# A change to a kernel

A Trainium2 kernel in raw Bass. Each change is traced through the code before it is run; then its result is given, and at the end why.

## The inputs

From the reference program:

~~~python
kernel_name = 'mk_macaron_d2_jaxref_r8_f82ae6'
~~~

The reference program's inputs, by name, type and shape:

~~~text
L0_attn_x: float32 [8, 512, 128]
L0_attn_q_w1: float32 [128, 128]
L0_attn_q_b1: float32 [128]
L0_attn_q_w2: float32 [128, 128]
L0_attn_q_b2: float32 [128]
L0_attn_k_w1: float32 [128, 128]
L0_attn_k_b1: float32 [128]
L0_attn_k_w2: float32 [128, 128]
L0_attn_k_b2: float32 [128]
L0_attn_v_w: float32 [128, 128]
L0_attn_v_b: float32 [128]
L0_attn_g_w: float32 [128, 128]
L0_attn_g_b: float32 [128]
L0_attn_p_w: float32 [128, 128]
L0_attn_p_b: float32 [128]
L0_ffn_gate_w: float32 [128, 24]
L0_ffn_gate_b: float32 [24]
L0_ffn_w1: float32 [24, 128, 512]
L0_ffn_b1: float32 [24, 512]
L0_ffn_w2: float32 [24, 512, 128]
L0_ffn_b2: float32 [24, 128]
L1_attn_wq: float32 [128, 128]
L1_attn_wk: float32 [128, 128]
L1_attn_wv: float32 [128, 128]
L1_ffn_router_w: float32 [128, 8]
L1_ffn_router_b: float32 [8]
L1_ffn_sw1: float32 [128, 256]
L1_ffn_sb1: float32 [256]
L1_ffn_sw2: float32 [256, 128]
L1_ffn_sb2: float32 [128]
L1_ffn_rw1: float32 [8, 128, 256]
L1_ffn_rb1: float32 [8, 256]
L1_ffn_rw2: float32 [8, 256, 128]
L1_ffn_rb2: float32 [8, 128]
~~~

## The kernel

This version passes the check below. Parts that the changes do not touch are left out, as marked.

~~~python
from collections import defaultdict, namedtuple
from contextlib import ExitStack
import concourse.bass as bass
import numpy as np
from concourse import mybir
F32 = mybir.dt.float32
F16 = mybir.dt.float16
I32 = mybir.dt.int32
ALU = mybir.AluOpType
ACT = mybir.ActivationFunctionType
AX = mybir.AxisListType
VECTOR, SYNC = mybir.EngineType.DVE, mybir.EngineType.SP
P = 128
D = 128
BATCHES, SEQ = 8, 512
STREAMS = 2
SB = BATCHES // STREAMS
BT = SEQ // P
# ... lines 19 to 24 left out
HEAD_DIM = D // HEADS
HEAD_SCALE = HEAD_DIM ** -0.5
ATTN_SCALE = D ** -0.5
SEL_VALUE = 4.0
LOW_ROW = 32
class Layer:
    def __init__(self, name, experts, hidden, teams):
        self.name, self.E, self.H, self.teams = name, experts, hidden, teams
        self.chunks = hidden // P
        self.members, self.nt = SB // teams, NT // teams
        pairs = self.nt * P * TOP_K
        bound = (pairs - experts) // P + experts
        self.tiles = -(-bound // BT) * BT
        self.unit = SEQ // hidden
        self.units = self.tiles // self.unit
        self.groups = self.tiles // BT
        self.block = hidden + P // 2 + self.chunks
    def team(self, b):
        return b // self.members
    def batches(self, team):
        return range(team * self.members, (team + 1) * self.members)
# ... lines 46 to 52 stand in the diff
ROUNDS = len(LAYER)
MATS = ["q1", "k1", "v", "g", "q2", "k2", "p", "wq", "wq_swap", "wk", "wk_swap", "wv"]
def columns(widths):
    at, out = 0, {}
    for name, n in widths:
        out[name] = (at, at + n)
        at += n
    return out, at
WCOL, WCOLS = columns([(m, D) for m in MATS] + [
    ("gate_w0", L0.E), ("gate_w1", L1.E), ("gate_b0", L0.E), ("gate_b1", L1.E),
    ("sw1", L1.H), ("sw2", L1.chunks * D), ("q_b1", 1), ("k_b1", 1), ("v_b", 1), ("g_b", 1), ("sb1", L1.chunks)])
BCOL, BCOLS = columns([("b2_0", D), ("b2_1", D), ("q_b2", D), ("k_b2", D), ("p_b", D), ("sb2", D)])
CCOL, CCOLS = columns([("ident", P), ("heads", D), ("causal", P), ("cos", SEQ), ("sin", SEQ),
                       ("carry0", L0.E * L0.nt), ("carry1", L1.E * L1.nt), ("rev0", L0.E), ("rev1", L1.E), ("iota", 1), ("one", 1)])
HCOL, HCOLS = columns([("ident", P), ("before", P), ("ones", P)])
FILLER = "filler"
URGENT = "urgent"
GPSIMD_IDLE = "gpsimd idle"
PASS_TIME = 0.0535
# ... lines 72 to 82 left out
        self.at, self.before, self.landings = {}, {}, {None: 0}
# ... lines 84 to 92 left out
def interleave(streams):
# ... lines 94 to 97 left out
    while parts:
        able = [p for p in parts if not p.children and due(p) <= now]
        urgent = [p for p in able if p.filler_since is None]
# ... lines 101 to 116 left out
        if told is FILLER:
            p.filler_since = now
        elif told is URGENT:
            p.filler_since = None
        elif told is GPSIMD_IDLE:
            p.wants_gpsimd = True
        elif isinstance(told, list):
            p.children = len(told)
            parts += [Part(steps, p.ready + n * BATCH_STAGGER, p) for n, steps in enumerate(told)]
# ... lines 126 to 132 left out
BANKS = {"turn_a": 1, "turn_g": 1, "turn_x": 1, "score": 1, "shared1": 2, "shared2": 1, "r_rank": 1, "r_send": 1, "l1": 1, "la_qk": 2, "la_vg": 2,
         "la_second": 2, "la_heads": 1, "la_mix": 2, "la_out": 1, "ca_q": 2, "ca_k": 2, "ca_v": 1, "ca_score": 1, "ca_flip": 1,
         "ca_out": 1}
class Plan:
    def __init__(self):
# ... lines 138 to 140 left out
        self.fetched, self.turned, self.second, self.blocks, self.hid, self.y = Pool(3), Pool(2), Pool(5), Pool(5), Pool(3), Pool(2)
        interleave([self.stream(0), self.stream(1), self.prepare()])
        self.last_gated, self.last_normed = ({(ev.s, ev.p, LAYER[ev.p].team(ev.i)): ev.i for ev in self.order if ev.kind == kind}
                                             for kind in ("score", "norm_g"))
        self.gathers = defaultdict(list)
        for ev in self.order:
            if ev.kind == "gather":
                self.gathers[ev.s, ev.p, LAYER[ev.p - 1].team(ev.i)].append(ev.i)
    def add(self, *ev):
        ev = Ev(*ev)
        self.order.append(ev)
        for j in range(BANKS.get(ev.kind, 0)):
            self.banks.take((ev, j))
        for j in range(BANKS.get(ev.kind, 0)):
            if ev.kind != "r_rank":
                self.banks.give((ev, j))
        return ev
    def claim(self, pool, *users, wait=0.5, landings=1):
        while len(pool.free) < len(users):
            yield 0, wait
# ... lines 161 to 168 stand in the diff
        norm, turn = Ev("norm_" + role, s, p, b), Ev("turn_" + role, s, p, b)
        if role == "a":
            yield from self.claim(self.xn, norm)
        self.add(*norm)
        self.norms.take(norm)
        self.norms.give(norm)
        yield 0, 6.0
        yield from self.claim(self.xt, turn)
        self.add(*turn)
        if role == "a":
            self.xn.give(norm)
        yield 0.9, 3.0
    def gate(self, s, p, b):
        layer = LAYER[p]
        yield from self.normed("g", s, p, b)
        self.add("score", s, p, b)
        if layer is L1:
            self.add("shared1", s, p, b)
# ... lines 187 to 253 left out
    def route(self, s, p, team):
        layer, user = LAYER[p], Ev("set", s, p, SB)
        if layer is L0:
# ... lines 257 to 259 left out
        yield 0, (1.0 if layer is L0 else 4.0)
# ... lines 261 to 271 left out
        if layer is L0:
            self.sets.give(user)
        yield 0, 2.5, INDIRECT_TIME * TOP_K * layer.nt
# ... lines 275 to 279 left out
    def bring(self, s, p, unit):
        ev = self.add("bring", s, p, unit)
        self.blocks.take(ev)
        self.second.take(ev, LAYER[p].unit)
    def first(self, s, p, unit):
        ev = self.add("l1", s, p, unit)
# ... lines 286 to 288 left out
    def then(self, s, p, unit):
# ... lines 290 to 295 left out
        self.hid.give(Ev("l1", s, p, unit))
        self.blocks.give(Ev("bring", s, p, unit))
        self.second.give(Ev("bring", s, p, unit))
    def y_store(self, s, p, g):
        ev = self.add("ystore", s, p, g)
# ... lines 301 to 303 left out
    def experts(self, s, p, team):
# ... lines 305 to 308 left out
        groups, named, brought, ready, full = list(layer.rows(team)), units[0], units[0], [], []
# ... lines 310 to 317 left out
        def bring_ahead(unit, spare):
            nonlocal brought, named
            while brought <= min(unit, units[-1]) and min(len(self.blocks.free), len(self.second.free)) > spare:
                if brought == named:
                    self.add("regs", s, p, group_of(brought))
# ... lines 323 to 334 left out
                if ready:
                    yield from finish(ready.pop(0))
                else:
                    yield 0, 0.3
                fetch_ahead(unit, 0)
                turn_ahead(unit)
                bring_ahead(unit, 0)
            fetch_ahead(unit + 2 * BT // layer.unit, 0)
            turn_ahead(unit + BT // layer.unit // 2)
            self.first(s, p, unit)
            ready.append(unit)
            stored, last = len(full), unit == units[-1]
            while len(ready) > (0 if last else HIDDEN_AHEAD):
                yield from finish(ready.pop(0))
            while full and (stored or last):
                self.y_store(s, p, full.pop(0))
                stored -= 1
            bring_ahead(unit + WEIGHTS_AHEAD, 0)
            yield pe_time, pe_time
    def stream(self, s):
        yield 0, STREAM_DELAY * s
        for p in range(ROUNDS):
            if LAYER[p].teams > 1:
                break
            yield from self.round(s, p, 0)
        yield [self.team(s, p, team) for team in range(LAYER[p].teams)]
    def round(self, s, p, team):
        yield [self.batch(s, p, b) for b in LAYER[p].batches(team)]
        yield from self.route(s, p, team)
        yield from self.experts(s, p, team)
        yield URGENT
        yield 0, 3.0
    def team(self, s, p, team):
        layer = LAYER[p]
        for later in range(p, ROUNDS):
            yield from self.round(s, later, team)
        yield [self.batch(s, ROUNDS, b) for b in layer.batches(team)]
class Signal:
    def __init__(self, sem, order, raises, s=None, layer=None):
        self.sem, self.value, self.raises = sem, {}, raises
        total = 0
        for ev in order:
            if ev.kind in raises and (s is None or ev.s == s) and (ev.kind != "r_send" or layer in (None, LAYER[ev.p])):
                self.value[ev] = total
                total += raises[ev.kind]
    def after(self, ev, j=None):
        n = self.raises[ev.kind] if j is None else j + 1
# ... lines 382 to 384 left out
        self.do, self.passed = engine, {}
    def wait_ge(self, signal, value):
        if self.passed.get(signal, 0) < value:
            self.passed[signal] = value
            self.do.wait_ge(signal.sem, value)
class Landing:
    def __init__(self, sem, pool):
        self.sem, self.pool = sem, pool
# ... lines 393 to 396 left out
def tiles(ap, n=BT):
# ... lines 398 to 400 left out
def macaron_program(nc, x_in, w_in, bias_in, const_in, half_in, blocks_0, w2_0, blocks_1, w2_1, x_out):
    with ExitStack() as ctx:
# ... lines 403 to 408 left out
        def slots(name, n, shape=(SEQ,), dt=F32):
            mem = sb(name, [P, n, *shape], dt)
            return [mem[:, i] for i in range(n)]
        x_res = [sb(f"x_res{s}", [P, NT, D], F32) for s in range(STREAMS)]
        weights = sb("weights", [P, WCOLS], F32)
        const = sb("const", [P, CCOLS], F32)
        half = sb("half", [P, HCOLS], F16)
        bias = sb("bias", [P, BCOLS], F16)
        blocks = {layer: sb(f"blocks_{layer.name}", [P, layer.E * layer.block], F32) for layer in (L0, L1)}
        expert_block = slots("expert_block", plan.blocks.n, (max(l.block * l.unit for l in (L0, L1)),))
        slot_index = [sb(f"slot_index{s}", [P, TOP_K, NT], I32) for s in range(STREAMS)]
        share = [sb(f"share{s}", [P, TOP_K, NT], F32) for s in range(STREAMS)]
        tile_expert = [sb(f"tile_expert{s}", [1, 2, MAX_TILES], I32) for s in range(STREAMS)]
        xn_mem, xt_mem = slots("xn", plan.xn.n), slots("xt", plan.xt.n)
        set_mem = slots("set", 2, (6, SEQ))
        rows_mem = slots("rows_sent", STREAMS * SB)
        score_mem = slots("scores", STREAMS, (L0.E * NT,))
        got_mem = slots("got", plan.got.n)
# ... lines 427 to 433 stand in the diff
        rows_dram = [[nc.dram_tensor(f"rows{s}_{n}", [(L1.tiles if n else L0.tiles) * P, D], F32, kind="Internal").ap()
                      for n in range(L1.teams)] for s in range(STREAMS)]
        y_dram = {layer: [[nc.dram_tensor(f"y_{layer.name}{s}_{n}", [layer.tiles * P, D], F32, kind="Internal").ap()
                           for n in range(layer.teams)] for s in range(STREAMS)] for layer in (L0, L1)}
        heads_dram = [nc.dram_tensor(f"heads{i}", [HEADS, D, SEQ // HEADS], F32, kind="Internal").ap() for i in range(BATCHES)]
        def wcol(name):
            return weights[:, WCOL[name][0]:WCOL[name][1]]
        def bcol(name):
            return bias[:, BCOL[name][0]:BCOL[name][1]]
        def ccol(name):
            return const[:, CCOL[name][0]:CCOL[name][1]]
        def hcol(name):
            return half[:, HCOL[name][0]:HCOL[name][1]]
        def block_of(layer, e):
            return block_parts(blocks[layer][:, e * layer.block:(e + 1) * layer.block], layer.H)
        first_select = block_of(L0, 0)[1]
        def x_view(ap, s, b):
            return ap[s * SB + b].rearrange("(t p) d -> p t d", p=P)
        def x_of(ev):
            return x_res[ev.s][:, BT * ev.i:BT * ev.i + BT, :]
        def bank_of(ev, j=0):
# ... lines 455 to 462 left out
        def route_parts(ev, layer, team):
            n, nt, by_token = layer.E * layer.nt, layer.nt, "p (t e) -> p t e"
            if layer is L0:
                wide, _ = set_of(ev, SB)
                wide, marks = [w[:, 0:n] for w in wide[0:3]], wide[3].bitcast(F16)
            else:
                mem = route_wide[ev.s * layer.teams + team]
                wide, marks = [mem[:, n * k:n * k + n] for k in range(3)], mem[:, 3 * n:].bitcast(F16)
            small = route_small[layer][ev.s * layer.teams + team]
            S = score_mem[ev.s][:, team * n:(team + 1) * n].rearrange(by_token, t=nt)
            O = [wide[k].rearrange(by_token, t=nt) for k in range(TOP_K)]
            return n, nt, S, O, wide[2], (marks[:, 0:n], marks[:, n:2 * n], marks[:, 2 * n:2 * n + layer.E]), small[:, 0, :], small[:, 1, :]
        def dram_rows(memory, ev):
            team, g = divmod(ev.i, LAYER[ev.p].groups)
            return memory[ev.s][team][g * BT * P:(g + 1) * BT * P]
        def team_before(ev, team):
            return LAYER[ev.p - 1].team(LAYER[ev.p].batches(team)[0])
        def signal(name, s=None, layer=None, **raises):
            return Signal(ctx.enter_context(nc.semaphore(name)), order, raises, s, layer)
        def signals(name, layer=None, **raises):
            return [signal(f"{name}{s}", s, layer, **raises) for s in range(STREAMS)]
        def landing(name, pool):
            return [Landing(ctx.enter_context(nc.semaphore(f"{name}{i}")), pool) for i in range(pool.n)]
        class Loaded:
            def __init__(self, name):
                self.sem = ctx.enter_context(nc.semaphore(name))
# ... lines 489 to 495 stand in the diff
        fetch_landed = landing("fetch_landed", plan.fetched)
        second_landed = landing("second_landed", plan.second)
        y_stored = landing("y_stored", plan.y)
        got_landed = landing("got_landed", plan.got)
        heads_moved = [[Loaded(f"heads_moved{s}_{b}") for b in range(SB)] for s in range(STREAMS)]
        turned = signals("turned", turn_a=1, turn_g=1)
        rows_turned = signals("rows_turned", turn_x=1)
        scored = signals("scored", score=1)
        shared_hidden = signals("shared_hidden", shared1=2)
        shared_out = signals("shared_out", shared2=1)
        ranked = signals("ranked", r_rank=1, r_send=1)
        attn_made = signals("attn_made", la_qk=2, la_vg=2, la_second=2, la_heads=1, la_mix=2, la_out=1, ca_q=2, ca_k=2, ca_v=1,
                            ca_score=1, ca_flip=1, ca_out=1)
        hidden_made = signals("hidden_made", l1=1)
        expert_out = signals("expert_out", l2=1)
        xt_done = signals("xt_done", turn_a=1, turn_g=1)
        rows_copied = signals("rows_copied", turn_x=1)
        shared_gelu = signals("shared_gelu", shared1=2)
        route_exp = signals("route_exp", L0, r_soft=1, r_send=1)
# ... lines 515 to 517 left out
        hidden_gelu = signals("hidden_gelu", l1=1)
# ... lines 519 to 522 left out
        bias_split = signal("bias_split", bias=1)
        exp_asked = signals("exp_asked", L0, r_soft=1, r_send=1)
# ... lines 525 to 539 left out
        step = Loaded("vector_step")
        zero_made = signal("zero_made", zero=1)
        def bank_read(ev, j):
# ... lines 543 to 557 left out
            if kind == "l1":
# ... lines 559 to 587 left out
        def set_read(user):
            _, s, p, b = user
# ... lines 590 to 598 left out
        def xt_read(turn):
            _, s, p, b = turn
            if turn.kind == "turn_g":
                return shared_hidden[s].after(Ev("shared1", s, p, b)) if LAYER[p] is L1 else scored[s].after(Ev("score", s, p, b))
# ... lines 603 to 605 left out
        def tensor_program():
# ... lines 607 to 619 left out
            def turn_rows(ev):
                rows, bk = Ev("fetch", *ev[1:]), bank_of(ev)
                slot = plan.fetched.at[rows]
                t.wait_ge(*fetch_landed[slot].after(rows))
# ... lines 624 to 627 left out
            def selects_loaded():
                t.wait_ge(*bias_split.after(Ev("bias", 0, 0, 0)))
                t.wait_ge(blocks_loaded[L0], 16)
            def score(ev):
# ... lines 632 to 636 left out
                for i, at in enumerate(spans(BT)):
                    m = t.do.matmul(bk[:, E * i:E * i + E], xt[:, at], wcol("gate_w0" if layer is L0 else "gate_w1"), start=True, stop=True)
                m.then_inc(scored[ev.s].sem, 1)
            def shared1(ev):
                xt = xt_of("g", ev)
                for c, at in enumerate(spans(L1.chunks)):
# ... lines 643 to 645 left out
            def shared2(ev):
                bk, hidden = bank_of(ev), set_of(ev, ev.i)[0][0:L1.chunks]
# ... lines 648 to 650 left out
                for at in spans(BT):
                    t.do.matmul(bk[:, at], first_select, bcol("sb2"), start=True, stop=False)
                    for c, cols in enumerate(spans(L1.chunks)):
                        m = t.do.matmul(bk[:, at], hidden[c][:, at], wcol("sw2")[:, cols], start=False, stop=(c == L1.chunks - 1))
                m.then_inc(shared_out[ev.s].sem, 1)
            def rank(ev):
                layer = LAYER[ev.p]
                n, _, _, _, _, (mark, carry, lastc), _, _ = route_parts(ev, layer, ev.i)
# ... lines 659 to 666 left out
            def name_experts(ev):
                layer = LAYER[ev.p]
                bk, ej = bank_of(ev), route_small[layer][ev.s * layer.teams + ev.i][:, 0, 0:1]
# ... lines 670 to 672 left out
            def linear_first(ev, mats):
# ... lines 674 to 676 left out
                for j, mat in enumerate(mats):
                    bank_free(ev, j)
                    t.do.matmul(bank_of(ev, j)[:, :], wcol(mat), xt, start=True, stop=True).then_inc(attn_made[ev.s].sem, 1)
            def linear_second(ev):
                hidden = set_of(ev, ev.i)[0][0:2]
                selects_loaded()
                for j, (mat, b2) in enumerate((("q2", "q_b2"), ("k2", "k_b2"))):
# ... lines 684 to 690 left out
            def linear_heads(ev):
                (_, _, _, _, qs, ks), _ = set_of(ev, ev.i)
# ... lines 693 to 695 left out
                for i, at in enumerate(spans(BT)):
                    m = t.do.matmul(bk[:, 0:D], ks[:, at], qs[:, at], start=(i == 0), stop=(i == BT - 1))
                m.then_inc(attn_made[ev.s].sem, 1)
            def linear_mix(ev):
                (mix, _, v, _, _, _), _ = set_of(ev, ev.i)
                t.wait_ge(*masked[ev.s].after(Ev("la_heads", *ev[1:])))
                bank_free(ev, 1)
                t.do.matmul(bank_of(ev, 1)[:, 0:1], mix[:, 0:D], ccol("one"), start=True, stop=True).then_inc(attn_made[ev.s].sem, 1)
                t.wait_ge(*attn_gelu[ev.s].after(Ev("la_vg", *ev[1:]), 0))
                bank_free(ev, 0)
                t.do.matmul(bank_of(ev, 0)[:, :], mix[:, 0:D], v, start=True, stop=True).then_inc(attn_made[ev.s].sem, 1)
# ... lines 707 to 721 left out
            def causal_score(ev):
                b, i = divmod(ev.i, BT)
                (q, _, k, _, _, _), _ = set_of(ev, b)
# ... lines 725 to 736 left out
            def causal_out(ev):
                b, i = divmod(ev.i, BT)
                (_, _, _, _, v, flipped), _ = set_of(ev, b)
# ... lines 740 to 742 left out
                for j, at in enumerate(spans(i + 1)):
                    m = t.do.matmul(bk[:, 0:D], flipped[:, at], v[:, at], start=(j == 0), stop=(j == i))
                m.then_inc(attn_made[ev.s].sem, 1)
            def layer1(ev):
                layer = LAYER[ev.p]
                H, C = layer.H, layer.chunks
                first = ev.i * layer.unit
                rows, bring = Ev("turn_x", ev.s, ev.p, first // BT), Ev("bring", *ev[1:])
                X = tiles(turned_mem[plan.turned.at[rows]])
                blk, hb = expert_block[plan.blocks.at[bring]], bank_of(ev)
                t.wait_ge(*rows_copied[ev.s].after(rows))
                t.wait_ge(*block_copied[ev.s].after(bring))
                bank_free(ev)
                for j in range(layer.unit):
                    w1 = block_parts(blk[:, j * layer.block:(j + 1) * layer.block], H)[0]
                    for c, at in enumerate(spans(C)):
# ... lines 759 to 761 left out
            def layer2(ev):
                layer = LAYER[ev.p]
                H, C = layer.H, layer.chunks
                first = ev.i * layer.unit
                l1, bring, group = Ev("l1", *ev[1:]), Ev("bring", *ev[1:]), Ev("out", ev.s, ev.p, first // BT)
                blk, second = expert_block[plan.blocks.at[bring]], second_mem[plan.second.at[bring]]
                hid, ob = hid_mem[plan.hid.at[l1]], bank_of(group)
                t.wait_ge(*hidden_gelu[ev.s].after(l1))
# ... lines 770 to 772 left out
                for j in range(layer.unit):
                    out = ob[:, D * ((first + j) % BT):D * ((first + j) % BT) + D]
                    select = block_parts(blk[:, j * layer.block:(j + 1) * layer.block], H)[1]
                    t.do.matmul(out, select, bcol("b2_0" if layer is L0 else "b2_1"), start=True, stop=False)
# ... lines 777 to 780 left out
            for ev in order:
# ... lines 782 to 820 left out
                elif kind == "l1":
# ... lines 822 to 824 left out
        def scalar_program():
# ... lines 826 to 833 left out
            def copy_rows(ev):
# ... lines 835 to 837 left out
                if old:
                    last = (old.i + 1) * BT // LAYER[old.p].unit - 1
                    a.wait_ge(*hidden_made[old.s].after(Ev("l1", old.s, old.p, last)))
                else:
                    a.wait_ge(*bias_split.after(Ev("bias", 0, 0, 0)))
                a.do.activation(turned_mem[slot], bank_of(ev)[:, :], ACT.Copy).then_inc(rows_copied[ev.s].sem, 1)
            def shared1(ev):
# ... lines 845 to 847 left out
                for c in range(L1.chunks):
                    a.wait_ge(*shared_hidden[ev.s].after(ev, c))
                    g = a.do.activation(set_of(ev, ev.i)[0][c], bank_of(ev, c)[:, :], ACT.Gelu, bias=wcol("sb1")[:, c:c + 1])
                    g.then_inc(shared_gelu[ev.s].sem, 1)
            def route_softmax(ev):
                n = L1.E * L1.nt
# ... lines 854 to 856 left out
            def route_gap(ev):
                gap = route_small[L0][ev.s][:, 0, L0.nt:2 * L0.nt]
                a.wait_ge(*exp_asked[ev.s].after(ev))
                a.do.activation(gap, gap, ACT.Exp).then_inc(route_exp[ev.s].sem, 1)
            def linear_first(ev, first, biases):
                before_set(a, ev, ev.i)
                for j, b1 in enumerate(biases):
                    a.wait_ge(*attn_made[ev.s].after(ev, j))
                    g = a.do.activation(set_of(ev, ev.i)[0][first + j], bank_of(ev, j)[:, :], ACT.Gelu, bias=wcol(b1))
                    g.then_inc(attn_gelu[ev.s].sem, 1)
            def linear_soft(ev):
                mags = set_of(ev, ev.i)[0][0:2]
                for j, mag in enumerate(mags):
# ... lines 870 to 872 left out
                for j, mag in enumerate(mags):
                    a.wait_ge(*attn_exp[ev.s].after(ev, j))
                    a.do.activation(mag, mag, ACT.Ln, bias=ccol("one")).then_inc(attn_exp[ev.s].sem, 1)
# ... lines 876 to 879 left out
            def causal_exp(ev):
# ... lines 881 to 886 left out
                e = a.do.activation(probs[:, 0:n], bank_of(ev)[:, 0:n], ACT.Exp, bias=small[:, 4 * i + 1:4 * i + 2], scale=ATTN_SCALE,
# ... lines 888 to 896 left out
            def hidden(ev):
                layer = LAYER[ev.p]
                H, C = layer.H, layer.chunks
                blk = expert_block[plan.blocks.at[Ev("bring", *ev[1:])]]
                hid, hb = hid_mem[plan.hid.at[ev]], bank_of(ev)
                a.wait_ge(*hidden_made[ev.s].after(ev))
                old = plan.hid.before[ev]
                if old:
                    a.wait_ge(*expert_out[old.s].after(Ev("l2", *old[1:])))
                for j in range(layer.unit):
                    b1 = block_parts(blk[:, j * layer.block:(j + 1) * layer.block], H)[2]
                    for c in range(C):
                        at = slice(j * H + c * P, j * H + c * P + P)
                        m = a.do.activation(hid[:, at], hb[:, at], ACT.Gelu, bias=b1[:, c:c + 1])
                m.then_inc(hidden_gelu[ev.s].sem, 1)
            def copy_y(ev):
                layer = LAYER[ev.p]
                ob = bank_of(Ev("out", *ev[1:]))
                a.wait_ge(*expert_out[ev.s].after(Ev("l2", ev.s, ev.p, (ev.i + 1) * BT // layer.unit - 1)))
                old = plan.y.before[ev]
# ... lines 917 to 924 stand in the diff
                if kind == "turn_a":
                    copy_turned(ev, "a")
                elif kind == "turn_g":
                    copy_turned(ev, "g")
                elif kind == "turn_x":
                    copy_rows(ev)
                elif kind == "shared1":
                    shared1(ev)
                elif kind == "r_soft":
                    route_softmax(ev)
                elif kind == "r_send" and LAYER[ev.p] is L0:
                    route_gap(ev)
                elif kind == "la_qk":
                    linear_first(ev, 0, ("q_b1", "k_b1"))
                elif kind == "la_vg":
                    linear_first(ev, 2, ("v_b", "g_b"))
                elif kind == "la_soft":
                    linear_soft(ev)
# ... lines 943 to 948 left out
                elif kind == "l1":
# ... lines 950 to 952 left out
        def vector_program():
# ... lines 954 to 959 left out
            def x_current(ev):
                old = x_written(ev)
                if old is None:
# ... lines 963 to 965 left out
            def split_biases(ev):
                raw, high = turned_mem, y_mem[1].bitcast(F16)
                v.do.memset(bias[:, :], 0.0)
# ... lines 969 to 974 left out
                for lo, hi in pieces:
                    v.do.tensor_copy(bias[0:LOW_ROW, lo:hi], high[0:LOW_ROW, lo:hi])
                    m = v.do.scalar_tensor_tensor(bias[low, lo:hi], raw[lo // SEQ][low, 0:hi - lo], 1 / SEL_VALUE, high[low, lo:hi],
                                                  ALU.mult, ALU.subtract)
                m.then_inc(bias_split.sem, 1)
            def norm(ev):
# ... lines 981 to 995 left out
                for _ in range(NEWTON_STEPS):
# ... lines 997 to 1005 left out
                for i in range(BT):
                    m = v.do.tensor_scalar(xn[:, D * i:D * i + D], x[:, BT * ev.i + i, :], mean_var[:, 2 * i:2 * i + 1], rstd[:, i:i + 1],
                                           ALU.subtract, ALU.mult)
                m.then_inc(norm_done[ev.s].sem, 1)
            def score(ev):
                layer = LAYER[ev.p]
                E = layer.E
                out = score_mem[ev.s][:, E * BT * ev.i:E * BT * (ev.i + 1)].rearrange("p (t e) -> p t e", t=BT)
                gate_b = wcol("gate_b0" if layer is L0 else "gate_b1")
# ... lines 1015 to 1017 left out
                m = v.do.tensor_tensor(out, bank_of(ev)[:, 0:BT * E].rearrange("p (t e) -> p t e", t=BT),
                                       gate_b.unsqueeze(1).to_broadcast([P, BT, E]), ALU.add)
                m.then_inc(scores_done[ev.s].sem, 1)
            def shared2(ev):
                v.wait_ge(*shared_out[ev.s].after(ev))
                x_current(ev)
                m = v.do.scalar_tensor_tensor(x_of(ev), tiles(bank_of(ev)[:, :]), 0.5, x_of(ev), ALU.mult, ALU.add)
                m.then_inc(x_done[ev.s].sem, 1)
            def route_softmax(ev):
                _, nt, S, _, _, _, sm, _ = route_parts(ev, L1, ev.i)
                top, total = sm[:, 0:nt], sm[:, nt:2 * nt]
# ... lines 1029 to 1031 left out
                m = v.do.tensor_tensor(S, S, top.unsqueeze(2).to_broadcast([P, nt, L1.E]), ALU.subtract)
# ... lines 1033 to 1036 left out
                then(v.do.tensor_tensor(S, S, total.unsqueeze(2).to_broadcast([P, nt, L1.E]), ALU.mult))
            def route_top(ev):
                layer, (team, k) = LAYER[ev.p], divmod(ev.i, TOP_K)
                E = layer.E
                n, nt, S, O, tmp, _, sm, _ = route_parts(ev, layer, team)
                value, pick = sm[:, (2 + k) * nt:(3 + k) * nt], sm[:, 4 * nt:5 * nt]
                rev = ccol("rev0" if layer is L0 else "rev1").unsqueeze(1).to_broadcast([P, nt, E])
                T = tmp.rearrange("p (t e) -> p t e", t=nt)
                if k == 0:
                    v.wait_ge(*scores_done[ev.s].after(Ev("score", ev.s, ev.p, plan.last_gated[ev.s, ev.p, team])))
                    v.wait_ge(const_loaded, 16)
                    if layer is L0:
# ... lines 1049 to 1052 left out
                then(v.do.tensor_tensor(T, S, value.unsqueeze(2).to_broadcast([P, nt, E]), ALU.is_equal))
                then(v.do.tensor_tensor(T, T, rev, ALU.mult))
                then(v.do.tensor_reduce(pick, T, AX.X, ALU.max))
                then(v.do.tensor_tensor(O[k], rev, pick.unsqueeze(2).to_broadcast([P, nt, E]), ALU.is_equal))
                if k == 0:
                    then(v.do.scalar_tensor_tensor(S, O[k], -3e38, S, ALU.mult, ALU.add))
            def route_rank(ev):
                E = LAYER[ev.p].E
                n, nt, _, O, tmp, (mark, carry, lastc), _, _ = route_parts(ev, LAYER[ev.p], ev.i)
                starts = ccol("carry0" if LAYER[ev.p] is L0 else "carry1")
# ... lines 1063 to 1065 left out
                m = v.do.tensor_copy(lastc, tmp.rearrange("p (e t) -> p e t", e=E)[:, :, nt - 1])
                m.then_inc(counted[ev.s].sem, 1)
            def route_slot(ev):
                layer = LAYER[ev.p]
                E = layer.E
                n, nt, _, O, tmp, _, sm, sm2 = route_parts(ev, layer, ev.i)
                ranks, bk = Ev("r_rank", *ev[1:]), bank_of(Ev("r_rank", *ev[1:]))
                pick = sm[:, 4 * nt:5 * nt]
# ... lines 1074 to 1083 left out
                m = v.do.tensor_tensor(tmp.rearrange("p (e t) -> p e t", e=E), bk[:, 0:n].rearrange("p (e t) -> p e t", e=E),
                                       base.unsqueeze(2).to_broadcast([P, E, nt]), ALU.add)
# ... lines 1086 to 1088 left out
                for k in range(TOP_K):
                    then(v.do.tensor_tensor(O[k], O[k], Rt, ALU.mult))
                    then(v.do.tensor_reduce(pick, O[k], AX.X, ALU.add))
                    m = v.do.tensor_copy(slot_index[ev.s][:, k, nt * ev.i:nt * ev.i + nt], pick)
# ... lines 1093 to 1095 left out
            def route_send(ev):
                layer = LAYER[ev.p]
                _, nt, _, _, _, _, sm, sm2 = route_parts(ev, layer, ev.i)
                E, bk, ej = layer.E, bank_of(ev), sm[:, 0:1]
                need, end, pick = sm2[:, E:2 * E], sm2[:, 2 * E:3 * E], sm[:, 4 * nt:5 * nt]
                value = [sm[:, 2 * nt:3 * nt], sm[:, 3 * nt:4 * nt]]
# ... lines 1102 to 1110 left out
                names = tile_expert[ev.s][0:1, :, layer.tiles * ev.i:layer.tiles * (ev.i + 1)]
                v.do.tensor_scalar(names[:, 0, :], bk[0:1, 0:layer.tiles], float(layer.block), None, ALU.mult)
                m = v.do.tensor_scalar(names[:, 1, :], bk[0:1, 0:layer.tiles], 1.0, None, ALU.mult)
                m.then_inc(experts_named[ev.s].sem, 1)
                S = share[ev.s][:, :, nt * ev.i:nt * ev.i + nt]
                if layer is L0:
                    gap = sm[:, nt:2 * nt]
# ... lines 1118 to 1127 left out
            def load_places(ev):
                layer = LAYER[ev.p]
                team = ev.i // layer.groups
                n = min(LOAD_GROUPS * BT, layer.tiles * (team + 1) - BT * ev.i)
                v.wait_ge(*experts_named[ev.s].after(Ev("r_send", ev.s, ev.p, team)))
                _, regs = nc.values_load_multi_w_load_instructions(
                    tile_expert[ev.s][0:1, 0, BT * ev.i:BT * ev.i + n], engines=[VECTOR], min_val=0, max_val=(layer.E - 1) * layer.block,
                    skip_runtime_bounds_check_because="the counts keep them in range")
                return {BT * ev.i + i: r for i, r in enumerate(regs)}
            def bring_block(ev, place):
                layer = LAYER[ev.p]
                blk = expert_block[plan.blocks.at[ev]]
                v.wait_ge(blocks_loaded[layer], 16)
                old = plan.blocks.before[ev]
                if old:
                    v.wait_ge(*expert_out[old.s].after(Ev("l2", *old[1:])))
                for j in range(layer.unit):
                    m = v.do.tensor_copy(blk[:, j * layer.block:(j + 1) * layer.block],
                                         blocks[layer][:, bass.ds(place[ev.i * layer.unit + j], layer.block)])
                m.then_inc(block_copied[ev.s].sem, 1)
            def add_experts(ev):
# ... lines 1149 to 1151 left out
                for pair in range(2):
                    user = got(ev, pair)
                    rows = got_mem[plan.got.at[user]]
                    v.wait_ge(*got_landed[plan.got.at[user]].after(user))
                    for k in range(TOP_K):
                        for i in range(2):
                            t, col = BT * ev.i + 2 * pair + i, D * (2 * i + k)
                            m = v.do.scalar_tensor_tensor(x[:, t, :], rows[:, col:col + D], S[:, k, t:t + 1], x[:, t, :], ALU.mult, ALU.add)
# ... lines 1160 to 1162 left out
            def linear_second(ev):
                mem, _ = set_of(ev, ev.i)
# ... lines 1165 to 1170 left out
            def linear_soft(ev):
                mem, _ = set_of(ev, ev.i)
# ... lines 1173 to 1175 left out
            def linear_heads(ev):
# ... lines 1177 to 1180 left out
                v.do.tensor_tensor(mix[:, 0:D], bank_of(ev)[:, 0:D], ccol("heads"), ALU.mult).then_inc(masked[ev.s].sem, 1)
            def linear_mix(ev):
                (_, o, vt, gt, _, _), small = set_of(ev, ev.i)
                z1, z2 = small[:, 0:1], small[:, 1:2]
                v.wait_ge(*attn_made[ev.s].after(ev, 0))
                v.do.tensor_scalar(z1, bank_of(ev, 1)[:, 0:1], float(D), None, ALU.add).then_inc(mixed[ev.s].sem, 1)
# ... lines 1187 to 1196 left out
            def linear_out(ev):
                v.wait_ge(*attn_made[ev.s].after(ev))
                x_current(ev)
                v.do.tensor_tensor(x_of(ev), tiles(bank_of(ev)[:, :]), x_of(ev), ALU.add).then_inc(x_done[ev.s].sem, 1)
            def causal_rope(ev, at):
                mem, _ = set_of(ev, ev.i)
# ... lines 1203 to 1205 left out
                for j, (out, table) in enumerate(((a, "cos"), (c, "sin"))):
# ... lines 1207 to 1223 left out
            def causal_out(ev):
# ... lines 1225 to 1228 left out
                m = v.do.scalar_tensor_tensor(xi, bank_of(ev)[:, 0:D], small[:, 4 * i + 3:4 * i + 4], xi, ALU.mult, ALU.add)
                m.then_inc(x_done[ev.s].sem, 1)
            place = {}
            for ev in order:
                kind = ev.kind
                if kind == "bias":
# ... lines 1235 to 1251 left out
                elif kind == "regs":
# ... lines 1253 to 1262 left out
                    linear_heads(ev)
                elif kind == "la_mix":
                    linear_mix(ev)
                elif kind == "la_out":
                    linear_out(ev)
                elif kind in ("ca_q", "ca_k"):
                    causal_rope(ev, 0 if kind == "ca_q" else 2)
                elif kind == "ca_score":
                    causal_top(ev)
                elif kind == "ca_flip":
                    causal_inverse(ev)
                elif kind == "ca_out":
                    causal_out(ev)
        def gpsimd_program():
            g = Lane(nc.gpsimd)
            def zero(ev):
                if ev.s == 0:
                    g.do.memset(y_mem[0], 0.0).then_inc(zero_made.sem, 1)
            def scatter(ev):
# ... lines 1282 to 1290 stand in the diff
                for b in LAYER[ev.p].batches(ev.i):
                    rows = rows_mem[SB * s + b]
                    for i in range(BT):
                        for k in range(TOP_K):
                            at = bass.IndirectOffsetOnAxis(ap=slot_index[s][:, k, BT * b + i:BT * b + i + 1], axis=0)
                            d = g.do.indirect_dma_start(rows_dram[s][ev.i], at, rows[:, D * i:D * i + D], None)
                            d.then_inc(scattered[s][b].sem, 16)
            def gather(ev):
                s = ev.s
                layer = LAYER[ev.p - 1]
                for n in reversed(layer.rows(layer.team(ev.i))):
                    stored = Ev("ystore", s, ev.p - 1, n)
                    g.wait_ge(*y_stored[plan.y.at[stored]].after(stored))
                for pair in range(2):
                    user = got(ev, pair)
                    slot = plan.got.at[user]
                    old = plan.got.before[user]
                    if old:
                        g.wait_ge(*x_done[old.s].after(Ev("add", old.s, old.p, old.i // 2), old.i % 2))
                    for i in range(2):
                        for k in range(TOP_K):
                            t, col = BT * ev.i + 2 * pair + i, D * (2 * i + k)
                            at = bass.IndirectOffsetOnAxis(ap=slot_index[s][:, k, t:t + 1], axis=0)
                            d = g.do.indirect_dma_start(got_mem[slot][:, col:col + D], None, y_dram[layer][s][layer.team(ev.i)], at)
                            d.then_inc(got_landed[slot].sem, 16)
            for ev in order:
                kind = ev.kind
                if kind == "zero":
                    zero(ev)
                elif kind == "r_send":
                    scatter(ev)
                elif kind == "gather":
                    gather(ev)
        def sync_program():
            y = Lane(nc.sync)
            def load_inputs():
                for b in range(SB):
                    y.do.dma_start(x_res[0][:, BT * b:BT * b + BT, :], x_view(x_in, 0, b)).then_inc(x_loaded[0][b].sem, 16)
# ... lines 1329 to 1348 stand in the diff
                n = min(LOAD_GROUPS * BT, layer.tiles * (team + 1) - BT * ev.i)
                y.wait_ge(*experts_named[ev.s].after(Ev("r_send", ev.s, ev.p, team)))
                _, regs = nc.values_load_multi_w_load_instructions(
                    tile_expert[ev.s][0:1, 1, BT * ev.i:BT * ev.i + n], engines=[SYNC], min_val=0, max_val=layer.E - 1,
                    skip_runtime_bounds_check_because="the counts keep them in range")
                return {BT * ev.i + i: r for i, r in enumerate(regs)}
            def bring_second(ev, expert):
                layer = LAYER[ev.p]
                H, slot = layer.H, plan.second.at[ev]
                w2 = (w2_0 if layer is L0 else w2_1).rearrange("e p h -> p e h")
                old = plan.second.before[ev]
                if old:
                    y.wait_ge(*expert_out[old.s].after(Ev("l2", *old[1:])))
                for j in range(layer.unit):
                    dst = second_mem[slot][:, j * H:(j + 1) * H].unsqueeze(1)
                    y.do.dma_start(dst, w2[:, bass.ds(expert[ev.i * layer.unit + j], 1)]).then_inc(second_landed[slot].sem, 16)
            def fetch(ev):
                slot = plan.fetched.at[ev]
                for b in reversed(LAYER[ev.p].batches(ev.i // LAYER[ev.p].groups)):
# ... lines 1368 to 1371 left out
                src = dram_rows(rows_dram, ev).rearrange("(t p) d -> p t d", p=P)
                y.do.dma_start(tiles(fetched_mem[slot]), src).then_inc(fetch_landed[slot].sem, 16)
            def store_y(ev):
# ... lines 1375 to 1377 left out
                if ev.p and LAYER[ev.p - 1] is layer:
                    for b in reversed(plan.gathers[ev.s, ev.p, ev.i // layer.groups]):
                        for pair in range(2):
                            user = Ev("got", ev.s, ev.p, 2 * b + pair)
                            y.wait_ge(*got_landed[plan.got.at[user]].after(user))
                dst = dram_rows(y_dram[layer], ev).rearrange("(t p) d -> p t d", p=P)
                y.do.dma_start(dst, tiles(y_mem[slot])).then_inc(y_stored[slot].sem, 16)
            def move_heads(ev):
                (_, o, _, _, merged, _), _ = set_of(ev, ev.i)
                moved = heads_moved[ev.s][ev.i]
                hd = heads_dram[ev.s * SB + ev.i]
                y.wait_ge(*gated[ev.s].after(ev))
                y.do.dma_start(hd.rearrange("c p a -> p c a"), o.rearrange("p (c a) -> p c a", c=HEADS)).then_inc(moved.sem, 16)
                y.wait_ge(moved, 16)
                y.do.dma_start(merged, hd.rearrange("c (n h) a -> (c n) (h a)", h=HEADS)).then_inc(moved.sem, 16)
            def store(ev):
                y.wait_ge(*x_done[ev.s].after(x_written(ev)))
                y.do.dma_start(x_view(x_out, ev.s, ev.i), x_of(ev)).then_inc(x_stored.sem, 16)
            load_inputs()
# ... lines 1397 to 1407 stand in the diff
                elif kind == "fetch":
                    fetch(ev)
                elif kind == "ystore":
                    store_y(ev)
                elif kind == "la_mix":
                    move_heads(ev)
                elif kind == "store":
                    store(ev)
            y.wait_ge(x_stored, 16 * BATCHES)
        sync_program()
        tensor_program()
        scalar_program()
        vector_program()
        gpsimd_program()
def constants():
    f = np.float32
    c = np.zeros((P, CCOLS), f)
    def put(name, value):
# ... lines 1426 to 1430 left out
    inv_freq = f(1) / f(10000.0) ** (np.arange(0, D, 2, dtype=f) / f(D))
# ... lines 1432 to 1434 left out
    for name, l in (("carry0", L0), ("carry1", L1)):
        put(name, np.tile((np.arange(l.nt) > 0).astype(f), l.E)[None, :])
    put("rev0", (L0.E - np.arange(L0.E)).astype(f)[None, :])
    put("rev1", (L1.E - np.arange(L1.E)).astype(f)[None, :])
# ... lines 1439 to 1445 left out
def expert_blocks(layer, w1, b1):
    blocks = np.zeros((P, layer.E, layer.block), np.float32)
    blocks[:, :, :layer.H] = w1.transpose(1, 0, 2)
    select = blocks.view(np.float16)[:, :, 2 * layer.H:2 * layer.H + P]
    for e in range(layer.E):
        select[e, e, :] = select[LOW_ROW + e, e, :] = SEL_VALUE
    blocks[:, :, layer.H + P // 2:] = b1.reshape(layer.E, layer.chunks, P).transpose(2, 0, 1)
    return blocks.reshape(P, -1)
def second_blocks(layer, w2):
    return w2.reshape(layer.E, layer.chunks, P, D).transpose(0, 2, 1, 3).reshape(layer.E, P, layer.H)
def kernel(**inputs):
# ... lines 1457 to 1459 left out
    swap = np.arange(D) ^ 1
    turn = np.arange(D).reshape(HEADS, HEAD_DIM).T.ravel()
# ... lines 1462 to 1468 left out
    for name, m in (("gate_w0", a["L0_ffn_gate_w"]), ("gate_w1", a["L1_ffn_router_w"]),
                    ("gate_b0", a["L0_ffn_gate_b"][None, :]), ("gate_b1", a["L1_ffn_router_b"][None, :]), ("sw1", a["L1_ffn_sw1"]),
                    ("sw2", a["L1_ffn_sw2"].reshape(L1.chunks, P, D).transpose(1, 0, 2).reshape(P, -1)),
                    ("q_b1", a["L0_attn_q_b1"][:, None]), ("k_b1", a["L0_attn_k_b1"][:, None]), ("v_b", a["L0_attn_v_b"][turn][:, None]),
                    ("g_b", a["L0_attn_g_b"][turn][:, None]), ("sb1", a["L1_ffn_sb1"].reshape(L1.chunks, P).T)):
        w[:, WCOL[name][0]:WCOL[name][1]] = m
    rows = np.zeros((P, BCOLS), np.float32)
    for name, m in (("b2_0", a["L0_ffn_b2"]), ("b2_1", a["L1_ffn_rb2"]),
                    ("q_b2", a["L0_attn_q_b2"][turn][None, :]), ("k_b2", a["L0_attn_k_b2"][turn][None, :]), ("p_b", a["L0_attn_p_b"][None, :]),
                    ("sb2", a["L1_ffn_sb2"][None, :])):
        for at in (0, LOW_ROW):
            rows[at:at + m.shape[0], BCOL[name][0]:BCOL[name][1]] = m
    c, h = constants()
    arrays = {"x": a["L0_attn_x"], "w": w, "bias_rows": rows, "const": c, "half": h,
              "blocks_0": expert_blocks(L0, a["L0_ffn_w1"], a["L0_ffn_b1"]), "w2_0": second_blocks(L0, a["L0_ffn_w2"]),
              "blocks_1": expert_blocks(L1, a["L1_ffn_rw1"], a["L1_ffn_rb1"]), "w2_1": second_blocks(L1, a["L1_ffn_rw2"])}
# ... lines 1485 to 1487 left out
    args.append(nc.dram_tensor("out_0_dram", (BATCHES, SEQ, D), F32, kind="ExternalOutput").ap())
# ... lines 1489 to 1491 left out
~~~

## The check

Each version is built for the chip and then run in the instruction-level simulator with its race detector on. The run must end, and the outputs must be finite and agree with the reference within bounds. A version can fail by a data race, a semaphore race, a deadlock, NaN or inf, wrong values, a read of memory that it has not written, or a refusal by the build. The simulator fills memory that was never written with NaN and refuses most reads of bytes that still belong to an earlier tile.

## Change 1, to the kernel above

~~~diff
--- before.py
+++ after.py
@@ -46,7 +46,7 @@
     def rows(self, team):
         return range(team * self.groups, (team + 1) * self.groups)
 L0 = Layer("l0", 24, 512, 1)
-L1 = Layer("l1", 8, 256, 2)
+L1 = Layer("l1", 8, 256, 1)
 MAX_TILES = max(l.tiles * l.teams for l in (L0, L1))
 assert L1.tiles <= L0.tiles and L0.teams == 1
 LAYER = [L0, L0, L1, L1]
@@ -161,8 +161,7 @@
         for user in users:
             pool.take(user, landings)
     def prepare(self):
-        for s in range(STREAMS):
-            self.add("zero", s, 0, 0)
+        self.add("zero", 0, 0, 0)
         yield 0, 20.0
         self.add("bias", 0, 0, 0)
     def normed(self, role, s, p, b):
@@ -427,7 +426,7 @@
         fetched_mem, turned_mem = slots("fetched", plan.fetched.n), slots("turned", plan.turned.n)
         second_mem, hid_mem, y_mem = slots("second", plan.second.n), slots("hid", plan.hid.n), slots("y", plan.y.n)
         norm_mem = slots("norm", 2, (48,))
-        route_small = {L0: slots("route_l0", STREAMS, (2, 96)), L1: slots("route_l1", STREAMS * L1.teams, (2, 40))}
+        route_small = {L0: slots("route_l0", STREAMS, (2, 96)), L1: slots("route_l1", STREAMS * L1.teams, (2, 5 * L1.nt))}
         route_wide = slots("route_wide", STREAMS * L1.teams, (4 * L1.E * L1.nt + L1.E // 2,))
         set_small = slots("set_small", 2, (16,))
         banks = [bank(f"bank{i}") for i in range(plan.banks.n)]
@@ -489,7 +488,7 @@
         x_loaded = [[Loaded(f"x_loaded{s}_{b}") for b in range(SB)] for s in range(STREAMS)]
         const_loaded, weights_loaded, half_loaded, bias_loaded = (Loaded(n + "_loaded") for n in ("const", "weights", "half", "bias"))
         blocks_loaded = {layer: Loaded(f"blocks_{layer.name}_loaded") for layer in (L0, L1)}
-        rows_zeroed = [Loaded(f"rows_zeroed{s}") for s in range(STREAMS)]
+        rows_zeroed = [[Loaded(f"rows_zeroed{s}_{n}") for n in range(L1.teams)] for s in range(STREAMS)]
         scattered = [[Loaded(f"scattered{s}_{b}") for b in range(SB)] for s in range(STREAMS)]
         SCATTERS = 16 * TOP_K * BT
         x_stored = Loaded("x_stored")
@@ -917,8 +916,8 @@
                 if old:
                     a.wait_ge(*y_stored[plan.y.at[old]].after(old))
                 else:
-                    for zeroed in rows_zeroed:
-                        a.wait_ge(zeroed, 16 * L1.teams)
+                    for zeroed in sum(rows_zeroed, []):
+                        a.wait_ge(zeroed, 16)
                 a.do.activation(y_mem[plan.y.at[ev]], ob[:, :], ACT.Copy).then_inc(y_copied[ev.s].sem, 1)
             for ev in order:
                 kind = ev.kind
@@ -1282,9 +1281,9 @@
                 s = ev.s
                 g.wait_ge(*norm_done[s].after(Ev("norm_g", s, ev.p, plan.last_normed[s, ev.p, ev.i])))
                 g.wait_ge(*slots_ready[s].after(Ev("r_slot", *ev[1:])))
-                if ev.p == 0:
-                    g.wait_ge(rows_zeroed[s], 16 * L1.teams)
-                else:
+                if ev.p == 0 or ev.p == 2 and ev.i:
+                    g.wait_ge(rows_zeroed[s][ev.i], 16)
+                if ev.p:
                     for n in reversed(LAYER[ev.p - 1].rows(team_before(ev, ev.i))):
                         fetch = Ev("fetch", s, ev.p - 1, n)
                         g.wait_ge(*fetch_landed[plan.fetched.at[fetch]].after(fetch))
@@ -1329,20 +1328,27 @@
                 y.do.dma_start(const[:, :], const_in).then_inc(const_loaded.sem, 16)
                 y.do.dma_start(weights[:, :], w_in).then_inc(weights_loaded.sem, 16)
                 y.do.dma_start(half[:, :], half_in).then_inc(half_loaded.sem, 16)
-                y.do.dma_start(blocks[L0][:, :], blocks_0).then_inc(blocks_loaded[L0].sem, 16)
+                load_biases()
+                zero_rows(0, 0)
                 for b in range(SB):
                     y.do.dma_start(x_res[1][:, BT * b:BT * b + BT, :], x_view(x_in, 1, b)).then_inc(x_loaded[1][b].sem, 16)
+                y.do.dma_start(blocks[L0][:, :], blocks_0).then_inc(blocks_loaded[L0].sem, 16)
+                zero_rows(1, 0)
                 y.do.dma_start(blocks[L1][:, :], blocks_1).then_inc(blocks_loaded[L1].sem, 16)
-            def load_biases(ev):
+                for s in range(STREAMS):
+                    for team in range(1, L1.teams):
+                        zero_rows(s, team)
+            def load_biases():
                 for r, lo in enumerate(range(0, BCOLS, SEQ)):
                     hi = min(lo + SEQ, BCOLS)
                     y.do.dma_start(turned_mem[r][:, 0:hi - lo], bias_in[:, lo:hi]).then_inc(bias_loaded.sem, 16)
-            def zero_rows(ev):
+            def zero_rows(s, team):
                 y.wait_ge(*zero_made.after(Ev("zero", 0, 0, 0)))
-                for n, rows in enumerate(rows_dram[ev.s]):
+                rows = rows_dram[s][team]
+                if True:
                     dst = rows.rearrange("(n p a) c -> p n (a c)", p=P, a=BT)
-                    src = y_mem[0].unsqueeze(1).to_broadcast([P, (L1.tiles if n else L0.tiles) // BT, BT * D])
-                    y.do.dma_start(dst, src).then_inc(rows_zeroed[ev.s].sem, 16)
+                    src = y_mem[0].unsqueeze(1).to_broadcast([P, (L1.tiles if team else L0.tiles) // BT, BT * D])
+                    y.do.dma_start(dst, src).then_inc(rows_zeroed[s][team].sem, 16)
             def load_experts(ev):
                 layer = LAYER[ev.p]
                 team = ev.i // layer.groups
@@ -1397,11 +1403,7 @@
             expert = {}
             for ev in order:
                 kind = ev.kind
-                if kind == "bias":
-                    load_biases(ev)
-                elif kind == "zero":
-                    zero_rows(ev)
-                elif kind == "regs":
+                if kind == "regs":
                     expert[ev.s, ev.p] = {**expert.get((ev.s, ev.p), {}), **load_experts(ev)}
                 elif kind == "bring":
                     bring_second(ev, expert[ev.s, ev.p])
~~~

### Trace

1. Hunks in the diff's order.
   - `L1 = Layer("l1", 8, 256, 1)`: the team count drops from 2 to 1. It alters `members`, `nt`, `tiles`, `groups`, every list sized by `L1.teams`, and the planner's branches on `teams`.
   - `prepare`: one `zero` event in place of two.
   - `route_small[L1]`: width 40 becomes `5 * L1.nt`.
   - `rows_zeroed`: one semaphore per stream and team.
   - `copy_y`: waits 16 on each of the flattened `rows_zeroed`.
   - `scatter`: new condition on `rows_zeroed[s][ev.i]`; the fetch waits now sit under `if ev.p:`.
   - `load_inputs`: biases and row zeroing are issued inside it, and the two block loads are reordered. `load_biases` and `zero_rows` change signature.
   - Sync loop: the `bias` and `zero` branches go.

2. Shapes for L1. `SB` is 4 and `BT` is 4, and the indexing of `x_res` by `BT * ev.i` gives `NT` = 16. With one team, `members` = 4 and `nt` = 16. With `TOP_K` = 2 (the column arithmetic uses two), pairs = 4096, bound = 4088 // 128 + 8 = 39, and `tiles` = 40. `unit` = 512 / 256 = 2, so there are 20 units and 10 groups. L0 has 24 experts: 4072 // 128 + 24 = 55, so `tiles` = 56. The assertion `L1.tiles <= L0.tiles` holds, and `MAX_TILES` stays 56.

3. Do the routing buffers fit? `route_small[L1]` goes from 4 slots of 2 x 40 words to 2 slots of 2 x 80: 320 words both times. The last field, `sm[:, 4 * nt:5 * nt]`, ends at 80. `sm2[:, 2 * E:3 * E]` ends at 24. `route_wide` goes from 4 x 260 to 2 x 516 words, which is 8 words fewer. In it `marks` needs 2n + 8 half words with n = 128, thus 264, and 516 - 384 = 132 words hold exactly 264. These fit.

4. Row zeroing. With `L1.teams` = 1, `rows_zeroed` is a list of two one-element lists. `zero_rows(0, 0)` and `zero_rows(1, 0)` each raise their own semaphore by 16; the loop over `range(1, 1)` issues nothing. Scatter at round 0 waits 16 on `[s][0]`. At round 2, `ev.i` is 0, so `ev.p == 2 and ev.i` is false; round 2 reuses the same DRAM rows and its order comes from the fetch waits. `copy_y` waits for both zeroings before the first overwrite of a `y_mem` slot, so the zero source is not overwritten early.

5. Is the source zeroed before the DMA, and are the names defined? `zero_rows` waits on `zero_made`, and GpSimd's `memset` runs for the remaining event with `s` = 0. `load_biases` and `zero_rows` are defined after `load_inputs`, but `load_inputs()` is called after all of them, so the closure resolves. Moving the bias load before `zero_rows(0, 0)` puts no wait in front of it; `copy_rows` with no older user still waits on `bias_split` before it writes `turned_mem`.

6. Which planner code depends on `teams`? `stream` is not in the diff and reads:
   `for p in range(ROUNDS): if LAYER[p].teams > 1: break`, then `yield from self.round(s, p, 0)`, and after the loop `yield [self.team(s, p, team) for team in range(LAYER[p].teams)]`.
   Before the change: p = 0 and 1 ran `round`, and p = 2 broke out, so `team` started at p = 2 and ran rounds 2 and 3 once.

7. The same loop after the change. `LAYER = [L0, L0, L1, L1]` and `ROUNDS` = 4. No layer has more than one team, so p = 0, 1, 2, 3 all run `round(s, p, 0)` and the loop ends without a break, with p = 3. The next line yields `team(s, 3, 0)`, whose `for later in range(p, ROUNDS)` runs `round(s, 3, 0)` a second time before the final `batch(s, ROUNDS, b)`. Round 3 is therefore planned twice per stream, with equal event tuples.

8. Does something collapse the duplicates? `add` does `self.order.append(ev)` without a test for presence, and each program walks `for ev in order`. In `Signal`, `self.value[ev] = total` is a dictionary write, and the later occurrence overwrites the earlier one while `total` keeps rising by both. The first copy's waits therefore use the second copy's totals.

9. Numbers for `hidden_made` of one stream, raised 1 per `l1`: rounds 0 and 1 give 56 each, round 2 gives 20, so the first round-3 unit 0 has prior total 132 and the second has 152. `value[Ev("l1", s, 3, 0)]` is 152. The return line of `after` is left out; its `n` is the event's own raise, which the count scheme adds to the total, giving 153.

10. Run the first copy. Tensor issues `l1(s, 3, 0)`, if its own waits even let it, bringing `hidden_made` to 133. Scalar's `hidden` for the first copy does `a.wait_ge(*hidden_made[ev.s].after(ev))`, thus waits for 153. Tensor's `layer2` for the first copy does `t.wait_ge(*hidden_gelu[ev.s].after(l1))`, also 153. The 153rd `l1` is the second copy's unit 0, which stands behind the first copy's `layer2` in Tensor's own program, since `round` finishes `experts` before `team` starts. Scalar cannot raise `hidden_gelu`, and Tensor cannot get past `layer2`: a cycle.

11. The stop comes even earlier on other engines. Scalar's `shared1` waits on `shared_hidden[ev.s].after(ev, c)` and Vector's `shared2` waits on `shared_out[ev.s].after(ev)`. `shared2` has 4 events in round 2 and 4 per copy of round 3, so the first batch's first copy waits for 9, while only 4 plus those of the first copy, at most 8, can have been raised before the second copy. The second copy's normalisation is Vector work behind that blocked wait in the same in-order stream. No wait can be met early here; the thresholds are too high, so the engines stall and do not race at these points.

12. What remains unseen: `Pool.take` and `give` on an already used key are left out, so a Python error while planning cannot be excluded. Slots of the first copy are also looked up through the second copy's `at` entries, which could disturb data, but the engines block in the first copy of round 3.

13. Weighing. The zeroing, loading and space changes close. The one certain fault is the repeated round 3, caused by the unbroken loop in `stream`; even with correct waits it would apply the round twice and give wrong values. The overwritten signal totals make the first copy wait for increments that only the second can produce, on every schedule. The forecast is a deadlock, with a build error from the pools as the lesser possibility.

Verdict before the run: it deadlocks (chance of passing: 3 in 100).

### Result

The version deadlocked.

~~~text
DeadlockException: Deadlock detected!
simulate(): machine quiescent with 17 timeline(s) still parked — deadlock:
  core 0 I-12961: parked on SemWait { wait: SyncWait { sync_type: semaphore, id: 147, ant_name: Some("turned0"), wait_mode: sem_ge_imm, wait_value: Some(25), wait_reg: None }, receive_overhead_ns: 4 }
  core 0 I-18226: parked on SemWait { wait: SyncWait { sync_type: semaphore, id: 135, ant_name: Some("got_landed0"), wait_mode: sem_ge_imm, wait_value: Some(832), wait_reg: None }, receive_overhead_ns: 7 }
  core 0 I-23307: parked on SemWait { wait: SyncWait { sync_type: semaphore, id: 188, ant_name: Some("x_done1"), wait_mode: sem_ge_imm, wait_value: Some(57), wait_reg: None }, receive_overhead_ns: 8 }
[cut]
~~~

## Trying a fix

Steps 7 and 8 found it. `turned0` at 25 fits the second copy's threshold standing in the first; `got_landed0` at 832 and `x_done1` at 57 likely follow, the list being cut. Stopping at the first `L1` round lets `team` plan rounds 2 and 3 once.

~~~diff
--- before.py
+++ after.py
@@ -354,5 +354,5 @@
         yield 0, STREAM_DELAY * s
         for p in range(ROUNDS):
-            if LAYER[p].teams > 1:
+            if LAYER[p] is L1:
                 break
             yield from self.round(s, p, 0)
~~~

The loop in `stream` now leaves at p = 2, so `team(s, 2, 0)` plans rounds 2 and 3 and the final batches exactly once, and each signal value belongs to one event. The patch adds no memory and no semaphore. The risk is a fault that the deadlock hid: a left-out wait in routing that assumed two teams, or a planner pool that cannot serve four batches in one team. L0 already runs in that form, which makes a pass likely. Chance of passing: 85 in 100.

The patched version passed the check.

The patched version passed, so the unbroken loop was the fault and no second fault showed; it was not run on a chip. The patch cures it and gives up no part of the change. Reading `turned0` at 25 as the second copy's threshold rests on the left-out body of `batch`. Another place to mend is after the loop in `stream`: when no break came, yield only the final batches. The zeroing and load hunks were not tested alone.

## Why change 1 failed

A planned event needs a tuple that enters `order` once, because `Signal` does `self.value[ev] = total` and keeps only the last total, so a wait in an earlier copy needs increments that stand later in the blocked engines' own programs. The rule comes from the code. Before the change `L1.teams` = 2 made `stream` break at round 2. A chip would hang too (not run).

The trace in hindsight. Steps 7 and 8 decided it: the unbroken loop and the overwritten totals. One false step: step 1 says "the two block loads are reordered"; only the `blocks_0` load moved, and it still precedes the `blocks_1` load. Recounts hold: 132 and 152 in step 9, 8 and 9 in step 11. Step 10 hedged rightly with "if its own waits even let it"; a `turned0` wait was parked, likely ahead of `layer1`. Steps 9 and 12 leaned on the left-out ends of `after` and `Pool`; the first run settles that planning and the build finish. The doubled round of step 13 is absent from the patched version.

To carry over. When a layer's `teams` count is lowered to 1, check every planner branch that used `teams > 1` to tell rounds apart, and check that no event tuple enters `order` twice while `Signal` keys its totals by that tuple.
